# Attention phase: score evictions merged, query/key normalisation cut into parts, attend calls regrouped, and the placement of the row-sum reciprocals rearranged

A Trainium2 kernel in raw Bass, reviewed for correctness before it was run.

## The reference

~~~python
import numpy as np
import jax
import jax.numpy as jnp
def _softmax(x, axis=-1):
    return jax.nn.softmax(x, axis=axis)
def _gelu(x):
    return jax.nn.gelu(x, approximate=True)
def _silu(x):
    return jax.nn.silu(x)
def _sigmoid(x):
    return jax.nn.sigmoid(x)
def _layernorm(x, axis=-1, eps=1e-05):
    m = jnp.mean(x, axis=axis, keepdims=True)
    v = jnp.var(x, axis=axis, keepdims=True)
    return (x - m) / jnp.sqrt(v + eps)
def _scatter_add(tgt, idx, src, axis=0):
    return tgt.at[idx].add(src)
def _segment_sum(src, seg, n):
    return jax.ops.segment_sum(src, seg, n)
kernel_name = 'mk_macaron_d1_jaxref_r4_f2dfef'
def setup_inputs(seed: int=0):
    np.random.seed(seed)
    _w = jnp.asarray
    def _L0_attn_setup():
        import jax, jax.numpy as jnp
        import numpy as np
        B, N, DIM = (4, 256, 256)
        H, DH = (16, 64)
        NUM_MEM = 4
        TOPK = 64
        QK_SCALE = 10.0
        def l2norm(t, eps=1e-12):
            return t / jnp.clip(jnp.linalg.norm(t, axis=-1, keepdims=True), eps)
        key = jax.random.key(seed)
        ks = jax.random.split(key, 12)
        s = 0.02
        inp = {'x': jax.random.normal(ks[0], (B, N, DIM), dtype=jnp.float32), 'Wq': jax.random.normal(ks[1], (DIM, H * DH), dtype=jnp.float32) * s, 'Wk': jax.random.normal(ks[2], (DIM, H * DH), dtype=jnp.float32) * s, 'Wv': jax.random.normal(ks[3], (DIM, H * DH), dtype=jnp.float32) * s, 'W_pre_th': jax.random.normal(ks[4], (H, H), dtype=jnp.float32) * (1.0 / H) ** 0.5, 'W_post_th': jax.random.normal(ks[5], (H, H), dtype=jnp.float32) * (1.0 / H) ** 0.5, 'mem_k': jax.random.normal(ks[6], (H, NUM_MEM, DH), dtype=jnp.float32), 'mem_v': jax.random.normal(ks[7], (H, NUM_MEM, DH), dtype=jnp.float32), 'head_scale_params': jnp.ones((1, H, 1, 1), dtype=jnp.float32), 'Wg': jax.random.normal(ks[8], (DIM, H * DH), dtype=jnp.float32) * s, 'bg': jnp.ones((H * DH,), dtype=jnp.float32), 'Wo': jax.random.normal(ks[9], (H * DH, DIM), dtype=jnp.float32) * s}
        return inp
    _L0_attn_in = _L0_attn_setup()
    def _L0_ffn_setup():
        import jax, jax.numpy as jnp
        import numpy as np
        B, S, DIM = (4, 1024, 256)
        BASE_COUPLING = 0.1
        NUM_CYCLES = 3
        def _gelu(x):
            return jax.nn.gelu(x, approximate=False)
        def _coupling_net(h, w1, b1, w2, b2, w3, b3, w4, b4):
            h = _gelu(h @ w1 + b1)
            h = _gelu(h @ w2 + b2)
            h = _gelu(h @ w3 + b3)
            return jax.nn.sigmoid(h @ w4 + b4)
        def _global_net(h, w1, b1, w2, b2, w3, b3):
            h = _gelu(h @ w1 + b1)
            h = _gelu(h @ w2 + b2)
            return jax.nn.sigmoid(h @ w3 + b3)
        def _twist(x):
            o_r, o_i, p_r, p_i = jnp.split(x, 4, axis=-1)
            return jnp.concatenate([p_r, -p_i, -o_r, o_i], axis=-1)
        key = jax.random.key(seed)
        ks = jax.random.split(key, 9)
        d = DIM
        def w(k, fan_in, fan_out):
            return jax.random.normal(k, (fan_in, fan_out), dtype=jnp.float32) / np.sqrt(fan_in).astype(np.float32)
        inp = {'x': jax.random.normal(ks[0], (B, S, d), dtype=jnp.float32)}
        cn_dims = [(d, d), (d, d // 2), (d // 2, d // 4), (d // 4, 1)]
        for i, (a, b) in enumerate(cn_dims):
            inp[f'cn_w{i + 1}'] = w(ks[1 + i], a, b)
            inp[f'cn_b{i + 1}'] = jnp.zeros((b,), dtype=jnp.float32)
        gc_dims = [(d, d // 2), (d // 2, d // 4), (d // 4, 1)]
        for i, (a, b) in enumerate(gc_dims):
            inp[f'gc_w{i + 1}'] = w(ks[5 + i], a, b)
            inp[f'gc_b{i + 1}'] = jnp.zeros((b,), dtype=jnp.float32)
        inp['adaptive_range'] = jnp.full((1,), 0.2, dtype=jnp.float32)
        return inp
    _L0_ffn_in = _L0_ffn_setup()
    _d = {'L0_attn_x': _L0_attn_in['x'], 'L0_attn_Wq': _L0_attn_in['Wq'], 'L0_attn_Wk': _L0_attn_in['Wk'], 'L0_attn_Wv': _L0_attn_in['Wv'], 'L0_attn_W_pre_th': _L0_attn_in['W_pre_th'], 'L0_attn_W_post_th': _L0_attn_in['W_post_th'], 'L0_attn_mem_k': _L0_attn_in['mem_k'], 'L0_attn_mem_v': _L0_attn_in['mem_v'], 'L0_attn_head_scale_params': _L0_attn_in['head_scale_params'], 'L0_attn_Wg': _L0_attn_in['Wg'], 'L0_attn_bg': _L0_attn_in['bg'], 'L0_attn_Wo': _L0_attn_in['Wo'], 'L0_ffn_cn_w1': _L0_ffn_in['cn_w1'], 'L0_ffn_cn_b1': _L0_ffn_in['cn_b1'], 'L0_ffn_cn_w2': _L0_ffn_in['cn_w2'], 'L0_ffn_cn_b2': _L0_ffn_in['cn_b2'], 'L0_ffn_cn_w3': _L0_ffn_in['cn_w3'], 'L0_ffn_cn_b3': _L0_ffn_in['cn_b3'], 'L0_ffn_cn_w4': _L0_ffn_in['cn_w4'], 'L0_ffn_cn_b4': _L0_ffn_in['cn_b4'], 'L0_ffn_gc_w1': _L0_ffn_in['gc_w1'], 'L0_ffn_gc_b1': _L0_ffn_in['gc_b1'], 'L0_ffn_gc_w2': _L0_ffn_in['gc_w2'], 'L0_ffn_gc_b2': _L0_ffn_in['gc_b2'], 'L0_ffn_gc_w3': _L0_ffn_in['gc_w3'], 'L0_ffn_gc_b3': _L0_ffn_in['gc_b3'], 'L0_ffn_adaptive_range': _L0_ffn_in['adaptive_range']}
    _x0 = _d['L0_attn_x']
    _d['L0_attn_x'] = jax.random.normal(jax.random.fold_in(jax.random.key(seed), 1), (8, 512, 256), dtype=_x0.dtype)
    del _x0
    return _d
def reference(L0_attn_x, L0_attn_Wq, L0_attn_Wk, L0_attn_Wv, L0_attn_W_pre_th, L0_attn_W_post_th, L0_attn_mem_k, L0_attn_mem_v, L0_attn_head_scale_params, L0_attn_Wg, L0_attn_bg, L0_attn_Wo, L0_ffn_cn_w1, L0_ffn_cn_b1, L0_ffn_cn_w2, L0_ffn_cn_b2, L0_ffn_cn_w3, L0_ffn_cn_b3, L0_ffn_cn_w4, L0_ffn_cn_b4, L0_ffn_gc_w1, L0_ffn_gc_b1, L0_ffn_gc_w2, L0_ffn_gc_b2, L0_ffn_gc_w3, L0_ffn_gc_b3, L0_ffn_adaptive_range):
    def _L0_attn_ref(x, Wq, Wk, Wv, W_pre_th, W_post_th, mem_k, mem_v, head_scale_params, Wg, bg, Wo):
        import jax, jax.numpy as jnp
        import numpy as np
        B, N, DIM = (4, 256, 256)
        H, DH = (16, 64)
        NUM_MEM = 4
        TOPK = 64
        QK_SCALE = 10.0
        def l2norm(t, eps=1e-12):
            return t / jnp.clip(jnp.linalg.norm(t, axis=-1, keepdims=True), eps)
        b, n, _ = x.shape
        q = (x @ Wq).reshape(b, n, H, DH).transpose(0, 2, 1, 3)
        k = (x @ Wk).reshape(b, n, H, DH).transpose(0, 2, 1, 3)
        v = (x @ Wv).reshape(b, n, H, DH).transpose(0, 2, 1, 3)
        mk = jnp.broadcast_to(mem_k[None], (b, H, NUM_MEM, DH))
        mv = jnp.broadcast_to(mem_v[None], (b, H, NUM_MEM, DH))
        k = jnp.concatenate([mk, k], axis=2)
        v = jnp.concatenate([mv, v], axis=2)
        q = l2norm(q)
        k = l2norm(k)
        dots = jnp.einsum('bhid,bhjd->bhij', q, k) * QK_SCALE
        dots = jnp.einsum('hg,bgij->bhij', W_pre_th, dots)
        mask_value = -jnp.finfo(dots.dtype).max
        j = n + NUM_MEM
        col_pos = jnp.arange(j) - NUM_MEM
        causal = jnp.arange(n)[:, None] < col_pos[None, :]
        dots = jnp.where(causal[None, None], mask_value, dots)
        top = jax.lax.top_k(dots, TOPK)[0]
        vk = top[..., -1:]
        dots = jnp.where(dots < vk, mask_value, dots)
        attn = jax.nn.softmax(dots, axis=-1)
        attn = jnp.einsum('hg,bgij->bhij', W_post_th, attn)
        out = jnp.einsum('bhij,bhjd->bhid', attn, v)
        out = out * head_scale_params
        out = out.transpose(0, 2, 1, 3).reshape(b, n, H * DH)
        gates = x @ Wg + bg
        out = out * jax.nn.sigmoid(gates)
        return out @ Wo
    def _L0_ffn_ref(x, cn_w1, cn_b1, cn_w2, cn_b2, cn_w3, cn_b3, cn_w4, cn_b4, gc_w1, gc_b1, gc_w2, gc_b2, gc_w3, gc_b3, adaptive_range):
        import jax, jax.numpy as jnp
        import numpy as np
        B, S, DIM = (4, 1024, 256)
        BASE_COUPLING = 0.1
        NUM_CYCLES = 3
        def _gelu(x):
            return jax.nn.gelu(x, approximate=False)
        def _coupling_net(h, w1, b1, w2, b2, w3, b3, w4, b4):
            h = _gelu(h @ w1 + b1)
            h = _gelu(h @ w2 + b2)
            h = _gelu(h @ w3 + b3)
            return jax.nn.sigmoid(h @ w4 + b4)
        def _global_net(h, w1, b1, w2, b2, w3, b3):
            h = _gelu(h @ w1 + b1)
            h = _gelu(h @ w2 + b2)
            return jax.nn.sigmoid(h @ w3 + b3)
        def _twist(x):
            o_r, o_i, p_r, p_i = jnp.split(x, 4, axis=-1)
            return jnp.concatenate([p_r, -p_i, -o_r, o_i], axis=-1)
        global_context = x.mean(axis=1, keepdims=True)
        gf = _global_net(global_context, gc_w1, gc_b1, gc_w2, gc_b2, gc_w3, gc_b3)
        out = x
        for _ in range(NUM_CYCLES):
            tf = _coupling_net(out, cn_w1, cn_b1, cn_w2, cn_b2, cn_w3, cn_b3, cn_w4, cn_b4)
            combined = 0.7 * gf + 0.3 * tf
            coupling = BASE_COUPLING + adaptive_range * (combined - 0.5) * 2.0
            out = out + coupling * _twist(out)
        return out
    x = L0_attn_x
    x = x + 0.5 * _L0_ffn_ref(_layernorm(x, axis=-1), L0_ffn_cn_w1, L0_ffn_cn_b1, L0_ffn_cn_w2, L0_ffn_cn_b2, L0_ffn_cn_w3, L0_ffn_cn_b3, L0_ffn_cn_w4, L0_ffn_cn_b4, L0_ffn_gc_w1, L0_ffn_gc_b1, L0_ffn_gc_w2, L0_ffn_gc_b2, L0_ffn_gc_w3, L0_ffn_gc_b3, L0_ffn_adaptive_range)
    x = x + _L0_attn_ref(_layernorm(x, axis=-1), L0_attn_Wq, L0_attn_Wk, L0_attn_Wv, L0_attn_W_pre_th, L0_attn_W_post_th, L0_attn_mem_k, L0_attn_mem_v, L0_attn_head_scale_params, L0_attn_Wg, L0_attn_bg, L0_attn_Wo)
    x = x + 0.5 * _L0_ffn_ref(_layernorm(x, axis=-1), L0_ffn_cn_w1, L0_ffn_cn_b1, L0_ffn_cn_w2, L0_ffn_cn_b2, L0_ffn_cn_w3, L0_ffn_cn_b3, L0_ffn_cn_w4, L0_ffn_cn_b4, L0_ffn_gc_w1, L0_ffn_gc_b1, L0_ffn_gc_w2, L0_ffn_gc_b2, L0_ffn_gc_w3, L0_ffn_gc_b3, L0_ffn_adaptive_range)
    return x
_drawn_inputs = setup_inputs
def setup_inputs(seed=0):
    import zlib
    import numpy as np
    out = dict(_drawn_inputs(seed))
    spreads = {'L0_attn_head_scale_params': (1.0, 0.6),
     'L0_attn_bg': (1.0, 0.6),
     'L0_ffn_cn_b1': (0.0, 2.0),
     'L0_ffn_cn_b2': (0.0, 2.0),
     'L0_ffn_cn_b3': (0.0, 2.0),
     'L0_ffn_gc_b1': (0.0, 0.8),
     'L0_ffn_gc_b2': (0.0, 0.8)}
    factors = {'L0_attn_mem_k': 3.057,
     'L0_attn_Wg': 8.0,
     'L0_ffn_cn_w1': 6.332,
     'L0_ffn_cn_w2': 6.633,
     'L0_ffn_cn_w3': 5.318,
     'L0_ffn_cn_w4': 5.936,
     'L0_ffn_gc_w1': 8.0,
     'L0_ffn_gc_w2': 8.0,
     'L0_ffn_gc_w3': 4.821}
    for name, (base, spread) in spreads.items():
        noise = np.random.default_rng([zlib.crc32(name.encode()), seed]).standard_normal(out[name].shape)
        drawn = base * np.exp(spread * noise) if base else spread * noise
        out[name] = jnp.asarray(drawn.astype(out[name].dtype))
    for name, factor in factors.items():
        out[name] = (out[name] * factor).astype(out[name].dtype)
    return out
~~~

## The kernel before

This version passed the check below.

Parts that the change does not touch are left out, as marked.

~~~python
import concourse.bass as bass
from concourse import mybir
import math
from contextlib import ExitStack
F32 = mybir.dt.float32
ALU = mybir.AluOpType
ACT = mybir.ActivationFunctionType
AX = mybir.AxisListType
B, N, D = 8, 512, 256
H, DH, MEM, TOPK = 16, 64, 4, 64
CYCLES = 3
P = 128
TPB = N // P
TILES = B * TPB
IG = 8
GPT = P // IG
GPB = N // IG
PAIRS = H // 2
HD = H * DH
J = N + MEM
HALF = P // 2
SBUFS = 8
EBUFS = 6
RBUFS = 4
XBUFS = 6
GBUFS = 3
PROJECT_AT = 8
GATES_AT = (6, 6, 6, 6)
V0_AT = 4
V1_AT = 4
LAG = 6
RAWS = 6
RING = 16
REDO_SBUFS = 6
REDO_LAG = 4
FMAX = float(3.4028234663852886e38)
LN_EPS = 1e-5
QK_SCALE = 10.0
I32 = mybir.dt.int32
WINDOW = 16
PARTS = 4
SPLIT_FROM = 44
TARGET = TOPK - 0.5
DAMP = 0.775
MASKED = -FMAX / 2
FIRST_TOP = TOPK // IG - 1
# ... lines 47 to 61 left out
def ffn_phase(nc, tag, X, W, x_dram, out_dram, setup=None, ahead=(), reload=()):
    with ExitStack() as c:
        def sb(name, shape):
            return c.enter_context(nc.sbuf_tensor(f"{tag}_{name}", shape, F32))
        def sem(name):
            return c.enter_context(nc.semaphore(f"{tag}_{name}"))
# ... lines 68 to 71 left out
        ST = sb("state", [P, 2, B, N])
# ... lines 73 to 84 left out
        wide_bank = [c.enter_context(nc.psum_tensor(f"{tag}_wide{i}", [P, 2, 512], F32)) for i in range(2)]
        bank2 = c.enter_context(nc.psum_tensor(f"{tag}_bank2", [P, 512], F32))
        bank3 = c.enter_context(nc.psum_tensor(f"{tag}_bank3", [P, 512], F32))
        pair_out = c.enter_context(nc.psum_tensor(f"{tag}_pair_out", [P, 2, 512], F32))
# ... lines 89 to 108 left out
        NU = CYCLES * B
        STEPS = NU + 3
        G_STEPS = {3: (0, 0), 4: (0, 1), 5: (0, 2), 7: (1, 0), 8: (1, 1), 9: (1, 2)}
        QUAD = B // 2
# ... lines 113 to 124 left out
        def wide_free(pe, *u):
# ... lines 126 to 129 left out
            if what == "x":
                pe.wait_ge(state_in, 2 * j + 2)
            elif what == "w1":
                pe.wait_ge(h1_ready, 2 * j + 2)
            else:
# ... lines 135 to 157 left out
        def _(dve):
# ... lines 159 to 188 left out
            def offsets(h):
                cols = slice(QUAD * h, QUAD * h + QUAD)
                dve.wait_ge(g_act, 3 * h + 3)
                nc.vector.tensor_scalar(offs[:, cols], gth[:, cols], W.sgn_ar07[:, 0:1], W.sgn01[:, 0:1], ALU.mult,
# ... lines 193 to 401 left out
def place_weights(nc, ctx, W):
    def sb(name, shape):
        return ctx.enter_context(nc.sbuf_tensor(name, shape, F32))
# ... lines 405 to 434 left out
def place_wide_weights(nc, ctx, W, tag, a):
    for name, shape in (("cn_w1", [P, 2, 256]), ("cn_w2", [P, 2, P]), ("gc_w1", [P, 2, P])):
        W.wide[name] = ctx.enter_context(nc.sbuf_tensor(f"{tag}_{name}", shape, F32))
    W.cn_w1, W.cn_w2, W.gc_w1 = (W.wide[n] for n in ("cn_w1", "cn_w2", "gc_w1"))
    return [(W.wide[n][:, :, :], a[n].rearrange("(k p) n -> p k n", p=P)) for n in ("cn_w1", "cn_w2", "gc_w1")]
class Setup:
    def __init__(self, nc, c, W, a, x1_dram):
        def tmp(name, shape):
            return c.enter_context(nc.sbuf_tensor(name, shape, F32))
        def sem(name):
            return c.enter_context(nc.semaphore(name))
# ... lines 446 to 507 left out
        for r in range(P // IG):
            rows = slice(IG * r, IG * r + IG)
            self.second.append((self.wpre[rows, :], bcast(a["W_pre_th"], [[1, IG], [H, H]], r // IG * IG)))
            self.second.append((self.wpost[rows, :], bcast(a["W_post_th"], [[1, IG], [H, H]], r // IG * IG)))
            self.second.append((self.wrow[rows, :], bcast(a["W_pre_th"], [[H, IG], [1, H]], r // IG * IG * H)))
        self.ffn_loads, self.attn_loads = len(self.first), len(self.second)
        self.ffn_builds = 8
    def load_ffn(self, sp):
        with self.nc.allow_non_contiguous_dma("small constants, once"):
            for dst, src in self.first:
                sp.dma_start(dst, src).then_inc(self.ffn_in, 16)
    def load_attention(self, sp):
# ... lines 520 to 571 left out
    def build_attention(self, dve):
# ... lines 573 to 589 left out
        link(nc.vector.reduce_sum(self.spread2[:, :], self.wrow[:, :], axis=AX.X))
        ts(self.spread2[:, :], self.spread2[:, :], QK_SCALE * QK_SCALE / DH, 1e-24, ALU.mult,
           ALU.max).then_inc(self.spread_sq, 1)
        link(nc.vector.reduce_sum(own2[:, :], W.ident[:, :].rearrange("p (m k) -> p m k", k=IG), axis=AX.X))
# ... lines 594 to 617 left out
    def keep_memory(self, act, bank):
        act.wait_ge(self.mk_t, 1)
        self.nc.scalar.copy(self.W.memkT[:, :, :], bank[:, 0:H * MEM].rearrange("p (h m) -> p h m", m=MEM))
def group_width(n):
    return n % GPB * IG + IG + MEM
def attention_phase(nc, W, token_weights, a, x_dram, out_dram, again):
    with ExitStack() as c:
        def sb(name, shape, dtype=F32):
            return c.enter_context(nc.sbuf_tensor(name, shape, dtype))
        def sem(name):
            return c.enter_context(nc.semaphore(name))
        Wq, Wk, Wv, Wg = token_weights
        KT = sb("KT", [P, PAIRS, J])
        V = sb("V", [P, TPB + 1, HD])
        xnT = [sb(f"xnT{i}", [P, 2, MEM + P]) for i in range(2)]
        QT = sb("QT", [P, PAIRS, P])
# ... lines 634 to 641 left out
        ssq = sb("ssq", [P, 2, H])
        rn = sb("rn", [P, 2, H])
        SC = sb("SC", [P, IG, J])
        raw = [sb(f"raw{i}", [P, J]) for i in range(RAWS)]
        S = [sb(f"S{i}", [P, J]) for i in range(SBUFS)]
        near = [sb(f"near{i}", [P, J]) for i in range(2)]
        E = [sb(f"E{i}", [P, J]) for i in range(EBUFS)]
# ... lines 649 to 670 left out
        R = [sb(f"R{i}", [P, P]) for i in range(RBUFS)]
        PT = [sb(f"PT{i}", [P, TPB, H, HALF]) for i in range(2)]
        PTtail = sb("PTtail", [P, H, IG])
        def bank(name):
            return c.enter_context(nc.psum_tensor(name, [P, 512], F32))
        bankD = c.enter_context(nc.psum_tensor("bankD", [P, 2, 512], F32))
# ... lines 677 to 714 left out
        rn_ready = sem("rn_ready")
        qk_ready = sem("qk_ready")
        halo = sem("halo")
        tail_rows_zero = sem("tail_rows_zero")
        tk = sem("tk")
        flagged = sem("flagged")
        flag_sum = sem("flag_sum")
        block = c.enter_context(nc.Block())
        NT, NG, NU = TILES, TILES * GPT, 2 * TILES
        def half_width(u):
            return (u % (2 * TPB)) * HALF + HALF + MEM
        def wide(n):
            return min(group_width(n), 512)
        def is_wide(n):
            return group_width(n) > 512
        def score_steps(u, q):
            w = half_width(u)
            steps = [("s", u, q, min(w, 512))]
            if q == 3 and w > 512:
                steps.append(("s", u, "last", w - 512))
            return steps
        def score_all(u):
            return [s for q in range(4) for s in score_steps(u, q)]
        def two(what, j):
            return [(what, j, 0), (what, j, 1)]
        def values_at(t, g):
            if g == 14 and t % TPB in (1, 2):
                return ("v", t + 1)
            if g == 14 and t == NT - 1:
                return ("w", t)
            return None
        def early_values(t, g):
            return t % TPB == 0 and g == V0_AT or t % TPB == 1 and g == V1_AT
# ... lines 748 to 789 left out
        def pe_use(pe, u, emit):
            if before[u]:
                pe.wait_ge(D_read, before[u])
            emit().then_inc(D_full, 1)
        def act_use(act, u, emit):
            act.wait_ge(D_full, place[u] + 1)
            emit().then_inc(D_read, 1)
# ... lines 797 to 806 left out
        def ring(ns):
            return slice(ns[0] % RING, ns[-1] % RING + 1)
        def col(n):
            return slice(n % RING, n % RING + 1)
        def in_batch(ns):
            return slice(ns[0] % GPB, ns[-1] % GPB + 1)
        def parity(n):
            return n // GPB % 2
        def group(n):
            return slice(n % GPB, n % GPB + 1)
        @block.sync
        def _(sp):
            for t in range(XBUFS):
                sp.dma_start(xt[t][:, :], x_dram[t * P:(t + 1) * P, :]).then_inc(x_in[t], 16)
            for n in range(NG):
# ... lines 822 to 825 left out
                w = group_width(n)
                sp.dma_start(raw[n % RAWS][:, 0:w], SC[g:P:IG, :, 0:w]).then_inc(raw_in[n % RAWS], 16)
                t = n // GPT - 3
                if t >= 0 and n % GPT == 2:
# ... lines 830 to 840 left out
        def _(pe):
            def xT(j):
                def emit():
                    for k in range(2):
                        last = nc.tensor.transpose(bankD[:, 0, k * P:(k + 1) * P], xn[:, k * P:(k + 1) * P], W.ident[:, :])
                    return last
                pe.wait_ge(xn_ready, j + 1)
                pe_use(pe, ("xT", j, 0), emit)
            def tokens(j, what, w, cols=slice(MEM, MEM + P), rows=P):
                wait_read(pe, ("xT", j, 0))
                if what in "vw":
                    pe.wait_ge(halo, j + 1)
                x = xnT[j % 2]
                for half in range(2):
                    def emit():
                        for k in range(2):
                            last = nc.tensor.matmul(bankD[0:rows, half, :], x[:, k, cols],
                                                    w[:, k, half * 512:half * 512 + 512], start=k == 0, stop=k == 1)
                        return last
                    pe_use(pe, (what, j, half), emit)
            def gates(j):
                x = xnT[j % 2]
                for half in range(2):
                    def emit():
                        for q in range(4):
                            for k in range(2):
                                lo = (4 * half + q) * P
                                last = nc.tensor.matmul(bankD[:, half, q * P:(q + 1) * P], Wg[:, k, lo:lo + P],
                                                        x[:, k, MEM:MEM + P], start=k == 0, stop=k == 1)
                        return last
                    pe_use(pe, ("g", j, half), emit)
            def turn_qk(j, i, what):
                pe.wait_ge(qk_ready, 2 * j + i + 1)
                for half in range(2):
                    def emit():
                        for q in range(4):
                            lo = (4 * half + q) * P
                            last = nc.tensor.transpose(bankD[:, half, q * P:(q + 1) * P], qk[:, i, lo:lo + P],
                                                       W.ident[:, :])
                        return last
                    pe_use(pe, (what, j, half), emit)
            def score(u, q):
                t, hh = divmod(u, 2)
                wait_read(pe, ("kT", t, 1))
                if u == 0:
                    pe.wait_ge(kmem, 2)
                for s in score_steps(u, q):
                    def emit():
                        first, quarters = (512, range(4)) if s[2] == "last" else (0, (q,))
                        for i, quarter in enumerate(quarters):
                            for side_ in range(2):
                                for r in range(2):
                                    rows, cols = slice(64 * r, 64 * r + 64), slice(64 * side_, 64 * side_ + 64)
                                    pair = 4 * side_ + quarter
                                    last = nc.tensor.matmul(bankD[cols, r, i * s[3]:(i + 1) * s[3]],
                                                            QT[rows, pair, HALF * hh:HALF * hh + HALF],
                                                            KT[rows, pair, first:first + s[3]],
                                                            start=True, stop=True, skip_group_check=True)
                        return last
                    pe_use(pe, s, emit)
            def mix(n):
                pe.wait_ge(raw_in[n % RAWS], 16 * (n // RAWS + 1))
                if n >= 2:
                    pe.wait_ge(S_out, n - 1)
# ... lines 905 to 912 left out
            def turn(n):
# ... lines 914 to 927 left out
                last.then_inc(turned, 1)
            def attend(u, pairs):
                t, hh = divmod(u, 2)
                if pairs[0] == 0:
# ... lines 932 to 940 left out
                for pair in pairs:
                    for jb in range(blocks):
                        for lo in range(2):
                            h = 2 * pair + lo
                            last = nc.tensor.matmul(bankM[64 * lo:64 * lo + 64, pair * HALF:(pair + 1) * HALF],
                                                    V[:, slot(t - blocks + 1 + jb), h * DH:(h + 1) * DH], PT[u % 2][:, jb, h, :],
                                                    start=jb == 0, stop=jb == blocks - 1, skip_group_check=True)
                    if hh:
                        for lo in range(2):
                            h = 2 * pair + lo
                            last = nc.tensor.matmul(
                                bankM[64 * lo:64 * lo + 64, (pair + 1) * HALF - IG:(pair + 1) * HALF],
                                V[:, slot(t + 1), h * DH:(h + 1) * DH], PTtail[:, h, :],
                                start=False, stop=True, skip_group_check=True)
                if pairs[-1] == PAIRS - 1:
# ... lines 956 to 973 left out
            for n0 in range(0, NG + LAG, 2):
                t, g = divmod(n0, GPT)
                live, ahead = n0 < NG, t + 1 < NT
                if live:
# ... lines 978 to 984 left out
                    if early_values(t, g):
                        tokens(t, "v", Wv, slice(0, P))
                    if g == 6:
                        score(2 * t + 1, 3)
# ... lines 989 to 999 left out
                if live:
# ... lines 1001 to 1007 left out
                        turn_qk(t + 1, 1, "kT")
                    if g == 10 and ahead:
                        score(2 * t + 2, 0)
                    if g == 12 and ahead:
                        score(2 * t + 2, 2)
                    if g == gates_turn(t):
                        gates(t)
                    if values_at(t, g):
                        what, j = values_at(t, g)
                        if what == "v":
                            tokens(j, "v", Wv, slice(0, P))
                        else:
                            tokens(j, "w", Wv, slice(P, P + MEM), MEM)
                if g == PROJECT_AT and 2 <= t < NT:
                    project(t - 2)
                if t and g % 8 < 6:
                    attend(2 * t - 2 + g // 8, ((0, 1, 2), (3, 4, 5), (6, 7))[g % 8 // 2])
            attend(NU - 1, range(PAIRS))
            project(NT - 2)
            project(NT - 1)
            pe.wait_ge(flagged, B)
            nc.tensor.matmul(bankB[0][:, 0:B], W.ones[:, :], flag[:, :], start=True, stop=True).then_inc(flag_sum, 1)
        @block.scalar
        def _(act):
            def xT(j):
                if j >= 2:
                    wait_read(act, ("g", j - 2, 1))
                act_use(act, ("xT", j, 0), lambda: nc.scalar.copy(
                    xnT[j % 2][:, :, MEM:MEM + P], bankD[:, 0, 0:D].rearrange("p (k n) -> p k n", k=2)))
            def project_qk(j, i, what):
                if j:
                    act.wait_ge(D_full, place[f"{'qk'[i]}T", j - 1, 1] + 1)
                if 2 * j + i:
                    act.wait_ge(ssq_done, 2 * j + i)
                for half in range(2):
                    cols = slice(half * 512, half * 512 + 512)
                    act.wait_ge(D_full, place[what, j, half] + 1)
                    ins = nc.scalar.activation(qksq[:, cols], bankD[:, half, :], ACT.Square)
                    if half:
                        ins.then_inc(sq_done, 1)
                    act_use(act, (what, j, half), lambda: nc.scalar.copy(qk[:, i, cols], bankD[:, half, :]))
            def values(j, what, rows=P):
                at = slot(j + (what == "w"))
                if j > TPB:
                    act.wait_ge(attended, 2 * ((j - TPB - 1) // TPB * TPB + TPB))
                for half in range(2):
                    act_use(act, (what, j, half), lambda: nc.scalar.copy(
                        V[0:rows, at, half * 512:half * 512 + 512], bankD[0:rows, half, :]))
            def memory_values(j):
                wait_read(act, ("v", j, 1))
                if j:
                    act.wait_ge(attended, 2 * j)
                with nc.allow_non_contiguous_dma("64 columns a head"):
                    act.dma_start(V[0:MEM, slot(j), :].rearrange("m (h d) -> m h d", d=DH),
                                  a["mem_v"].rearrange("h m d -> m h d")).then_inc(mem_in, 16)
            def gates(j):
                if j >= GBUFS:
                    act.wait_ge(projected, j - GBUFS + 1)
                for half in range(2):
                    def emit():
                        for q in range(4):
                            pair = 4 * half + q
                            last = nc.scalar.activation(gate[j % GBUFS][:, pair, :], bankD[:, half, q * P:(q + 1) * P],
                                                        ACT.Tanh, bias=W.bgh[:, pair:pair + 1], scale=0.5)
                        return last
                    act_use(act, ("g", j, half), emit)
            def qT(j):
                for half in range(2):
                    act_use(act, ("qT", j, half), lambda: nc.scalar.copy(
                        QT[:, 4 * half:4 * half + 4, :].rearrange("p q (u i g) -> p (q u) i g", u=2, i=IG),
                        bankD[:, half, :].rearrange("p (q g i) -> p q i g", q=8, i=IG)))
            def kT(j):
                t = j % TPB
                for half in range(2):
                    act_use(act, ("kT", j, half), lambda: nc.scalar.copy(
                        KT[:, 4 * half:4 * half + 4, MEM + t * P:MEM + (t + 1) * P],
                        bankD[:, half, :].rearrange("p (q n) -> p q n", q=4)))
            def score(u, q):
                if q == 0 and u:
                    for n in range(IG * u - RAWS, IG * u):
                        act.wait_ge(raw_in[n % RAWS], 16 * (n // RAWS + 1))
                for s in score_steps(u, q):
                    if s[2] == "last":
                        act_use(act, s, lambda: nc.scalar.copy(
                            SC[:, :, 512:512 + s[3]].rearrange("p (q r) m -> p r q m", r=2),
                            bankD[:, :, 0:4 * s[3]].rearrange("p r (q m) -> p r q m", q=4)))
                    else:
                        act_use(act, s, lambda: nc.scalar.copy(SC[:, 2 * q:2 * q + 2, 0:s[3]], bankD[:, :, 0:s[3]]))
            def evict(n):
                act.wait_ge(mixed, n + 1)
                if n >= SBUFS:
                    act.wait_ge(E_ready, n - SBUFS + 1)
                src = bankB[n % 2][:, 0:wide(n)]
                if is_ranked(n):
                    if is_wide(n):
                        nc.scalar.activation(S[n % SBUFS][:, 512:J], bankT[:, P:P + MEM], ACT.Identity,
                                             bias=W.aim_first[:, group(n)])
                    nc.scalar.activation(S[n % SBUFS][:, 0:wide(n)], src, ACT.Identity,
                                         bias=W.aim_first[:, group(n)]).then_inc(S_out, 1)
                else:
                    nc.scalar.copy(S[n % SBUFS][:, 0:wide(n)], src).then_inc(S_out, 1)
            def count_below(n):
                act.wait_ge(S_out, n + 1)
# ... lines 1111 to 1129 left out
            def out_PT(n):
# ... lines 1131 to 1135 left out
                blocks, at = t % TPB + 1, n % IG * IG
                last = nc.scalar.copy(PT[u % 2][:, 0:blocks, :, at:at + IG],
                                      bankC[n % 2][:, 0:blocks * P].rearrange("p (j h i) -> p j h i", h=H, i=IG))
                if g == GPT - 1:
                    if t:
                        act.wait_ge(attended, 2 * t)
                    else:
                        act.wait_ge(tail_rows_zero, 1)
                    last = nc.scalar.copy(PTtail[0:MEM, :, :], bankT[0:MEM, 0:P].rearrange("p (h i) -> p h i", i=IG))
                last.then_inc(PT_out, 1)
            xT(0)
# ... lines 1147 to 1206 left out
        def _(pool):
# ... lines 1208 to 1210 left out
            def copy_halo(j):
                dst = xnT[j % 2][:, :, 0:MEM]
                if j >= 2:
                    wait_read(pool, ("v", j - 2, 1))
                if j == 0:
                    nc.gpsimd.memset(dst, 0.0).then_inc(halo, 1)
                else:
                    wait_read(pool, ("xT", j - 1, 0))
                    nc.gpsimd.tensor_copy(dst, xnT[1 - j % 2][:, :, P:P + MEM]).then_inc(halo, 1)
            def norm(j, i):
                pool.wait_ge(ssq_done, 2 * j + i + 1)
                nc.gpsimd.tensor_tensor(rn[:, i, :], ssq[:, i, :], W.neghalf[:, 0:H], ALU.pow).then_inc(rn_ready, 1)
                pool.wait_ge(rn_ready, 2 * j + i + 1)
                wait_read(pool, ("qk"[i], j, 1))
                v = qk[:, i, :].rearrange("p (h d) -> p h d", d=DH)
                nc.gpsimd.tensor_tensor(v, v, rn[:, i, :].unsqueeze(2).to_broadcast([P, H, DH]),
                                        ALU.mult).then_inc(qk_ready, 1)
            def mask(n):
                w = group_width(n)
                pool.wait_ge(S_out, n + 1)
                nc.gpsimd.tensor_tensor(S[n % SBUFS][:, w - IG:w], S[n % SBUFS][:, w - IG:w], W.diagmask[:, :],
                                        ALU.add).then_inc(masked, 1)
            def threshold(ns):
                cols, steps = ring(ns), in_batch(ns)
                pool.wait_ge(below_done, ranked_upto(ns[-1]))
                nc.gpsimd.tensor_tensor(moved[:, cols], below[:, cols], W.aim_slope[:, steps],
                                        ALU.mult).then_inc(thr_moved, len(ns))
                pool.wait_ge(thr_moved, ranked_upto(ns[-1]))
                nc.gpsimd.tensor_tensor(minus_thr[:, cols], moved[:, cols], W.aim_base[:, steps],
                                        ALU.add).then_inc(thr_ready, len(ns))
            def sides(ns):
                cols = ring(ns)
# ... lines 1243 to 1292 left out
        def _(dve):
# ... lines 1294 to 1313 left out
            def squares(j, i):
                dve.wait_ge(sq_done, 2 * j + i + 1)
                if j:
                    dve.wait_ge(rn_ready, 2 * (j - 1) + i + 1)
                chain(nc.vector.reduce_sum(ssq[:, i, :], qksq[:, :].rearrange("p (h d) -> p h d", d=DH), axis=AX.X))
                nc.vector.tensor_scalar(ssq[:, i, :], ssq[:, i, :], 1e-24, None, ALU.max).then_inc(ssq_done, 1)
            def gate_half(u):
                t, hh = divmod(u, 2)
                cols = slice(HALF * hh, HALF * hh + HALF)
                dve.wait_ge(attended, u + 1)
                wait_read(dve, ("g", t, 1))
# ... lines 1325 to 1335 left out
                    dve.wait_ge(nmax_ready, n - RING + 1)
                row = S[n % SBUFS][:, 0:group_width(n)]
                if is_ranked(n):
                    dve.wait_ge(thr_ready, ranked_upto(n))
                    nc.vector.tensor_scalar(row, row, minus_thr[:, col(n)], None, ALU.add, ALU.max,
                                            accum_out=rmax[:, col(n)]).then_inc(max_done, 1)
                else:
                    nc.vector.reduce_max(rmax[:, col(n)], row, axis=AX.X).then_inc(max_done, 1)
            def is_split(n):
                return n % GPB >= SPLIT_FROM
            def candidates(n):
                return cand[:, n % GPB - SPLIT_FROM, :]
            def searched(n):
                return candidates(n) if is_split(n) else near[n % 2][:, 0:group_width(n)]
            flipped, kept_sum = {}, {}
            def sides_pair(n0):
                ranked = ranked_in(n0)
                if ranked:
                    cols = ring(ranked)
                    dve.wait_ge(side_done, ranked_upto(ranked[-1]))
                    flipped[n0] = step(nc.vector.tensor_scalar(flip[:, cols], side[:, cols].bitcast(I32), 31, 0x7FFFFFFF,
                                                               ALU.arith_shift_right, ALU.bitwise_or))
            def invert_pair(n0):
                both = (n0, n0 + 1)
                dve.wait_ge(tk, kept_sum[n0])
                if n0 >= RING:
                    dve.wait_ge(R_ready, n0 - RING + 2)
                nc.vector.reciprocal(rinv[:, ring(both)], rsum[:, ring(both)]).then_inc(E_ready, 2)
            def select_pair(n0):
                both = (n0, n0 + 1)
                ranked = ranked_in(n0)
# ... lines 1367 to 1419 left out
            def mark_batch(i):
                kept = key[:, i % 2, FIRST_TOP:GPB]
                split = key[:, i % 2, SPLIT_FROM:GPB].unsqueeze(2).to_broadcast([P, GPB - SPLIT_FROM, PARTS])
                nc.vector.scalar_tensor_tensor(
                    out=near[0][:, 0:PARTS * (GPB - SPLIT_FROM)].rearrange("p (n q) -> p n q", q=PARTS), in0=cand[:, :, 7:8 * PARTS:8], scalar=1.0, in1=split, op0=ALU.mult,
# ... lines 1425 to 1434 left out
            ln_stats(0)
            ln_apply(0)
            squares(0, 0)
            squares(0, 1)
            ln_stats(1)
            ln_apply(1)
            for n in range(4):
                row_max(n)
            squares(1, 0)
            squares(1, 1)
            for n0 in range(0, NG, 2):
                t, g = divmod(n0, GPT)
                more = 2 <= n0 and n0 + 2 < NG
                if more:
                    row_max(n0 + 2)
                if n0:
                    invert_pair(n0 - 2)
                sides_pair(n0)
                if more:
                    row_max(n0 + 3)
                if g == 2 and t + 2 < NT:
                    ln_stats(t + 2)
                select_pair(n0)
                if g == 6 and t + 2 < NT:
                    ln_apply(t + 2)
                if g % 8 == 2 and t:
                    gate_half(2 * t - 2 + g // 8)
                if g == 14 and t + 2 < NT:
                    squares(t + 2, 0)
                if g == 6 and t >= 2:
                    residual(t - 2)
                if g == 0 and t and t + 1 < NT:
                    squares(t + 1, 1)
                if (n0 + 2) % GPB == 0:
                    mark_batch(n0 // GPB)
            invert_pair(NG - 2)
            gate_half(NU - 2)
            gate_half(NU - 1)
            residual(NT - 2)
# ... lines 1474 to 1476 left out
def redo_phase(nc, W, token_weights, a, x_dram, out_dram, again):
    with ExitStack() as c:
        def sb(name, shape):
            return c.enter_context(nc.sbuf_tensor(f"redo_{name}", shape, F32))
        Wq, Wk, Wv, Wg = token_weights
        KT = sb("KT", [P, PAIRS, J])
        V = sb("V", [P, TPB + 1, HD])
        xnT = [sb(f"xnT{i}", [P, 2, MEM + P]) for i in range(2)]
        Q = sb("Q", [P, GPT, PAIRS, 32])
# ... lines 1486 to 1493 left out
        ssq = sb("ssq", [P, 2, H])
        rn = sb("rn", [P, 2, H])
        raw = [sb(f"raw{i}", [P, J]) for i in range(2)]
        S = [sb(f"S{i}", [P, J]) for i in range(REDO_SBUFS)]
# ... lines 1498 to 1500 left out
        E = [sb(f"E{i}", [P, J]) for i in range(4)]
# ... lines 1502 to 1504 left out
        R = [sb(f"R{i}", [P, P]) for i in range(2)]
        PT = sb("PT", [P, TPB + 1, H, P])
        oT = sb("oT", [P, PAIRS, P])
        def bank(name):
            return c.enter_context(nc.psum_tensor(f"redo_{name}", [P, 512], F32))
        bankA = bank("bankA")
        bankB = [bank(f"bankB{i}") for i in range(2)]
        bankC = [bank(f"bankC{i}") for i in range(2)]
        bankD = [bank(f"bankD{i}") for i in range(2)]
        bankM = bank("bankM")
        LASTG = GPB - 1
# ... lines 1516 to 1526 left out
        def body(mode, b):
            first = mode == "first"
            with ExitStack() as cs:
                def sem(name):
                    if name not in counters:
                        counters[name] = c.enter_context(nc.semaphore(f"redo_{name}"))
# ... lines 1533 to 1562 left out
                rn_ready = sem("rn_ready")
                qk_ready = sem("qk_ready")
                halo = sem("halo")
                block = cs.enter_context(nc.Block())
                NT = 1 if first else TPB
                NG = NT * GPT
                D_uses = []
                for T in range(NT):
# ... lines 1571 to 1574 left out
                    if T % TPB == 0:
                        steps = [x for x in steps if x[0] != "v"]
                    if first or T:
                        D_uses += [(T, x) for x in steps]
                    if T % TPB == 0 and not first:
                        D_uses += [(T, "v0"), (T, "v1")]
                def full(j):
                    return j if first else j - 1
                def D_bank(j, step):
                    return 0 if step == "xT" else int(step[-1])
# ... lines 1585 to 1590 left out
                def pe_use(pe, j, step, emit):
                    i, k = D_index(j, step)
                    d = D_bank(j, step)
                    if k:
                        pe.wait_ge(D_read[d], k)
                    emit(bankD[d]).then_inc(D_full, 1)
                def act_use(act, j, step, emit, also=None):
                    i, k = D_index(j, step)
                    d = D_bank(j, step)
                    act.wait_ge(D_full, i + 1)
                    if also:
                        also(bankD[d])
                    emit(bankD[d]).then_inc(D_read[d], 1)
                def wait_read(eng, j, *steps):
                    for step in steps:
# ... lines 1606 to 1608 left out
                def x_loads(j):
                    return 16 * (j // TPB + (first or j % TPB > 0))
                def tpar(j):
                    return j % 2
# ... lines 1613 to 1627 left out
                def dve_ssq(dve, j, i):
                    dve.wait_ge(sq_done, 2 * full(j) + i + 1)
                    if full(j):
                        dve.wait_ge(rn_ready, 2 * (full(j) - 1) + i + 1)
                    chain(dve, nc.vector.reduce_sum(ssq[:, i, :], qksq[:, :].rearrange("p (h d) -> p h d", d=DH),
                                                    axis=AX.X))
                    nc.vector.tensor_scalar(ssq[:, i, :], ssq[:, i, :], 1e-24, None, ALU.max).then_inc(ssq_done, 1)
# ... lines 1635 to 1637 left out
                def pool_halo(pool, j):
                    dst = xnT[tpar(j)][:, :, 0:MEM]
                    if j % TPB == 0:
                        if j:
                            wait_read(pool, j - 1, "xT")
                        nc.gpsimd.memset(dst, 0.0).then_inc(halo, 1)
                    elif j == 1:
                        nc.gpsimd.tensor_copy(dst, xnT[0][:, :, P:P + MEM]).then_inc(halo, 1)
                    else:
                        wait_read(pool, j - 1, "xT")
                        nc.gpsimd.tensor_copy(dst, xnT[1 - tpar(j)][:, :, P:P + MEM]).then_inc(halo, 1)
                def pool_norm(pool, j, i):
                    pool.wait_ge(ssq_done, 2 * full(j) + i + 1)
                    nc.gpsimd.tensor_tensor(rn[:, i, :], ssq[:, i, :], W.neghalf[:, 0:H], ALU.pow).then_inc(rn_ready, 1)
                    pool.wait_ge(rn_ready, 2 * full(j) + i + 1)
                    wait_read(pool, j, f"{'qk'[i]}0", f"{'qk'[i]}1")
                    v = qk[:, i, :].rearrange("p (h d) -> p h d", d=DH)
                    nc.gpsimd.tensor_tensor(v, v, rn[:, i, :].unsqueeze(2).to_broadcast([P, H, DH]),
                                            ALU.mult).then_inc(qk_ready, 1)
                def pe_xT(pe, j):
                    pe.wait_ge(xn_ready, full(j) + 1)
# ... lines 1659 to 1664 left out
                    pe_use(pe, j, "xT", emit)
                def pe_tokens(pe, j, what, w, cols=slice(MEM, MEM + P), rows=P):
                    if first or j:
                        wait_read(pe, j, "xT")
                        if what in "vw":
# ... lines 1670 to 1689 left out
                def pe_turn(pe, j, i, what):
                    pe.wait_ge(qk_ready, 2 * full(j) + i + 1)
                    for half in range(2):
                        def emit(d):
# ... lines 1694 to 2136 left out
        def matrices():
            for name in ("mix_in", "zeroed", "built"):
                if name not in counters:
                    counters[name] = c.enter_context(nc.semaphore(f"redo_{name}"))
# ... lines 2141 to 2200 left out
def build(nc, a, out):
    x1_dram = nc.dram_tensor("x1", ((TILES + 1) * P, D), F32, kind="Internal").ap()
    x2_dram = nc.dram_tensor("x2", (TILES * P, D), F32, kind="Internal").ap()
    rows = "b n d -> (b n) d"
    with ExitStack() as ctx:
        W = Weights()
        place_weights(nc, ctx, W)
        names = ("Wq", "Wk", "Wv", "Wg")
        token_weights = [ctx.enter_context(nc.sbuf_tensor(n, [P, 2, HD], F32)) for n in names]
        with nc.sbuf_tensor("X_first", [P, TILES, D], F32) as X, ExitStack() as own:
# ... lines 2211 to 2214 left out
        again = ctx.enter_context(nc.sbuf_tensor("again", [P, B], I32))
        attention_phase(nc, W, token_weights, a, x1_dram, x2_dram, again)
        redo_phase(nc, W, token_weights, a, x1_dram, x2_dram, again)
        with nc.sbuf_tensor("X_last", [P, TILES, D], F32) as X, ExitStack() as own:
            ffn_phase(nc, "ffn2", X, W, x2_dram, out.rearrange(rows), reload=place_wide_weights(nc, own, W, "last", a))
NAMES = {'x': 'L0_attn_x', 'Wq': 'L0_attn_Wq', 'Wk': 'L0_attn_Wk', 'Wv': 'L0_attn_Wv', 'Wg': 'L0_attn_Wg',
# ... lines 2221 to 2227 left out
def kernel(**inputs):
# ... lines 2229 to 2234 left out
    for short, name in NAMES.items():
        arr = _np.ascontiguousarray(inputs[name])
        arrays[f"in_{name}_dram"] = arr
        aps[short] = nc.dram_tensor(f"in_{name}_dram", arr.shape, _mybir.dt.from_np(arr.dtype),
                                    kind="ExternalInput").ap()
    out = nc.dram_tensor("out_0_dram", (B, N, D), _mybir.dt.float32, kind="ExternalOutput").ap()
# ... lines 2241 to 2244 left out
~~~

## The change

The version reduces fixed cost and latency in the attention phase. Narrow score units put two or four head quarters into one pair of PSUM banks, so the Scalar engine evicts them with one copy. The Pool engine normalises q and k in four head slices. The attend matmuls run in two larger groups, and most row-sum reciprocals are issued straight after their pair is selected so that later stages can start earlier.

~~~diff
--- before.py
+++ after.py
@@ -27,8 +27,9 @@
 PROJECT_AT = 8
 GATES_AT = (6, 6, 6, 6)
 V0_AT = 4
 V1_AT = 4
+NORM_PARTS = 4
 LAG = 6
 RAWS = 6
 RING = 16
 REDO_SBUFS = 6
@@ -726,10 +727,14 @@
         def wide(n):
             return min(group_width(n), 512)
         def is_wide(n):
             return group_width(n) > 512
+        def quarters_a_step(u):
+            return 4 if 4 * half_width(u) <= 512 else 2 if 2 * half_width(u) <= 512 else 1
         def score_steps(u, q):
             w = half_width(u)
+            if q % quarters_a_step(u):
+                return []
             steps = [("s", u, q, min(w, 512))]
             if q == 3 and w > 512:
                 steps.append(("s", u, "last", w - 512))
             return steps
@@ -869,9 +874,9 @@
                                                         x[:, k, MEM:MEM + P], start=k == 0, stop=k == 1)
                         return last
                     pe_use(pe, ("g", j, half), emit)
             def turn_qk(j, i, what):
-                pe.wait_ge(qk_ready, 2 * j + i + 1)
+                pe.wait_ge(qk_ready, NORM_PARTS * (2 * j + i + 1))
                 for half in range(2):
                     def emit():
                         for q in range(4):
                             lo = (4 * half + q) * P
@@ -885,9 +890,9 @@
                 if u == 0:
                     pe.wait_ge(kmem, 2)
                 for s in score_steps(u, q):
                     def emit():
-                        first, quarters = (512, range(4)) if s[2] == "last" else (0, (q,))
+                        first, quarters = (512, range(4)) if s[2] == "last" else (0, range(q, q + quarters_a_step(u)))
                         for i, quarter in enumerate(quarters):
                             for side_ in range(2):
                                 for r in range(2):
                                     rows, cols = slice(64 * r, 64 * r + 64), slice(64 * side_, 64 * side_ + 64)
@@ -1019,10 +1024,10 @@
                         else:
                             tokens(j, "w", Wv, slice(P, P + MEM), MEM)
                 if g == PROJECT_AT and 2 <= t < NT:
                     project(t - 2)
-                if t and g % 8 < 6:
-                    attend(2 * t - 2 + g // 8, ((0, 1, 2), (3, 4, 5), (6, 7))[g % 8 // 2])
+                if t and 2 <= g % 8 < 6:
+                    attend(2 * t - 2 + g // 8, (range(4), range(4, 8))[g % 8 // 2 - 1])
             attend(NU - 1, range(PAIRS))
             project(NT - 2)
             project(NT - 1)
             pe.wait_ge(flagged, B)
@@ -1090,8 +1095,13 @@
                     if s[2] == "last":
                         act_use(act, s, lambda: nc.scalar.copy(
                             SC[:, :, 512:512 + s[3]].rearrange("p (q r) m -> p r q m", r=2),
                             bankD[:, :, 0:4 * s[3]].rearrange("p r (q m) -> p r q m", q=4)))
+                    elif quarters_a_step(u) > 1:
+                        k = quarters_a_step(u)
+                        act_use(act, s, lambda: nc.scalar.copy(
+                            SC[:, 2 * q:2 * q + 2 * k, 0:s[3]].rearrange("p (q r) m -> p r q m", r=2),
+                            bankD[:, :, 0:k * s[3]].rearrange("p r (q m) -> p r q m", q=k)))
                     else:
                         act_use(act, s, lambda: nc.scalar.copy(SC[:, 2 * q:2 * q + 2, 0:s[3]], bankD[:, :, 0:s[3]]))
             def evict(n):
                 act.wait_ge(mixed, n + 1)
@@ -1222,10 +1232,14 @@
                 nc.gpsimd.tensor_tensor(rn[:, i, :], ssq[:, i, :], W.neghalf[:, 0:H], ALU.pow).then_inc(rn_ready, 1)
                 pool.wait_ge(rn_ready, 2 * j + i + 1)
                 wait_read(pool, ("qk"[i], j, 1))
                 v = qk[:, i, :].rearrange("p (h d) -> p h d", d=DH)
-                nc.gpsimd.tensor_tensor(v, v, rn[:, i, :].unsqueeze(2).to_broadcast([P, H, DH]),
-                                        ALU.mult).then_inc(qk_ready, 1)
+                for part in range(NORM_PARTS):
+                    heads = slice(part * H // NORM_PARTS, (part + 1) * H // NORM_PARTS)
+                    nc.gpsimd.tensor_tensor(
+                        v[:, heads, :], v[:, heads, :],
+                        rn[:, i, heads].unsqueeze(2).to_broadcast([P, H // NORM_PARTS, DH]),
+                        ALU.mult).then_inc(qk_ready, 1)
             def mask(n):
                 w = group_width(n)
                 pool.wait_ge(S_out, n + 1)
                 nc.gpsimd.tensor_tensor(S[n % SBUFS][:, w - IG:w], S[n % SBUFS][:, w - IG:w], W.diagmask[:, :],
@@ -1347,8 +1361,10 @@
                 return cand[:, n % GPB - SPLIT_FROM, :]
             def searched(n):
                 return candidates(n) if is_split(n) else near[n % 2][:, 0:group_width(n)]
             flipped, kept_sum = {}, {}
+            def deferred(n0):
+                return n0 >= 0 and n0 % GPT in (4, 8, 12)
             def sides_pair(n0):
                 ranked = ranked_in(n0)
                 if ranked:
                     cols = ring(ranked)
@@ -1446,16 +1462,18 @@
                 t, g = divmod(n0, GPT)
                 more = 2 <= n0 and n0 + 2 < NG
                 if more:
                     row_max(n0 + 2)
-                if n0:
+                if deferred(n0 - 2):
                     invert_pair(n0 - 2)
                 sides_pair(n0)
                 if more:
                     row_max(n0 + 3)
                 if g == 2 and t + 2 < NT:
                     ln_stats(t + 2)
                 select_pair(n0)
+                if not deferred(n0):
+                    invert_pair(n0)
                 if g == 6 and t + 2 < NT:
                     ln_apply(t + 2)
                 if g % 8 == 2 and t:
                     gate_half(2 * t - 2 + g // 8)
~~~

## The check

The check is the build for the chip, then a run in the instruction-level simulator with its race detector on. The run must end, and the outputs must be finite and agree with the reference within bounds. The ways it can end:

A. it passes
B. a data race: two accesses to the same memory (SBUF, PSUM or DRAM) that nothing orders, a PSUM bank conflict among them
C. a semaphore race: a wait that different increments can meet, or an increment or clear that is not ordered with a wait and can change what the wait sees
D. deadlock or hang: instructions wait on each other for ever, whether the build finds the cycle, the simulator stops, or the run times out
E. NaN or inf turns up in an output or on the way
F. wrong values: finite, but they differ from the reference by more than the check allows
G. a read of memory that was never written or still holds another tile's data, or an access out of bounds
H. the build refuses the kernel: no space, an operand or instruction that the hardware rules do not allow, or a check of the builder such as low-precision accumulation
I. the chip stops the program with an error

## The review, before the run

**Reciprocals (least trusted).** Previously `invert_pair(n0 - 2)` ran one trip late, so the tail call `invert_pair(NG - 2)` after the loop was needed. Now a pair that is not deferred is inverted in its own trip, and `deferred` is true only for `n0 % GPT in (4, 8, 12)`.

NG is 32·16 = 512, so the last pair is n0 = 510, and 510 % 16 = 14. It is not deferred, so it is inverted inside the loop. The diff does not touch the tail `invert_pair(NG - 2)`, which therefore inverts pair 510 a second time. Every other pair is inverted exactly once, in ascending order.

The second call writes `rinv[:, ring(both)]`, columns 14 and 15, again. Its waits are `tk >= kept_sum[510]` and `R_ready >= 510 - 16 + 2 = 496`, and both already held for the first call. The first call raised E_ready to 512, which releases whichever engine builds R for groups 510 and 511.

That engine is likely not Vector; Vector guards reuse of these columns with `dve.wait_ge(R_ready, ...)`. Reusing the columns safely would need R_ready at 512, and nothing visible waits for that. Only `mark_batch(7)` lies between the two writes. It works on key, cand and near, and its visible part shows no wait on the R builder.

The rewrite of `rinv` is therefore unordered with the reads for 510 and 511. The values are identical, so results would survive, but a race detector should object. E_ready ends at 514. Its waits are monotone and one engine increments it in order, so no hang or semaphore ambiguity follows.

**Earlier inversion elsewhere.** `kept_sum[n0]` is set by `select_pair(n0)`, which now directly precedes the call. R_ready is needed for n0-15, whose E_ready was given many trips before. No cycle found.

**Score packing.** `half_width` is 68, 132, 196, 260, … over u % 8. Packing is 4 (272 columns), 2 (264), 2 (392), then 1. All fit in 512 columns, and the 516-wide unit stays at 1, so the "last" step is unaffected.

Each matmul is a complete K=64 product with `start=True`, on disjoint columns. Bank r goes with row half r, as in the existing "last" step. Clearing written-bits across the bank is harmless because nothing accumulates.

The copy maps quarter i, bank r to head 2(q+i)+r through `"p (q r) m -> p r q m"`, which matches the old layout. The raw_in wait at `q == 0` still precedes the first SC write.

Skipped steps return `[]`. The hidden use list and the SP wait must go through `score_steps` or `score_all(u)[-1]`. A hidden `score_steps(u, 3)[-1]` would fail at build, which is a small risk.

**Normalisation.** Four slices of four heads cover all 16. qk_ready gains 4 per (j, i), and `turn_qk` waits `NORM_PARTS * (2*j + i + 1)`, so the counts agree. The rn_ready count is unchanged. qk is overwritten only after the transposes complete, through D_full. The redo phase has its own qk_ready and norm.

**Attend.** At g % 8 = 2 and 4 the index `g % 8 // 2 - 1` gives 0 and 1, so all eight pairs run once. `pairs[0]` and `pairs[-1]` work on a range. The group still ends at g % 8 = 4, so `attended` rises in the same trip as before.

Vector's `gate_half` at g = 2 waits for the PE trip at g = 4. That trip turns groups up to 16t-1, and E_ready has by then reached 16t+4. The second half needs 16t+8 at g = 10, which is also already given. No deadlock. Within bankM each pair finishes its accumulation, including the tail, before the next start.

**Numerics.** The arithmetic is the same and no reductions are reordered. The repeated reciprocal is not in place, so it is idempotent.

Chances: A 17%, B 68%, C 2%, D 3%, E 1%, F 2%, G 1%, H 5%, I 1%.

Forecast: B

## The result

The version failed with a data race.

~~~text
RaceCondition: Single-core race (core 0)
WRITE(rinv) without proper synchronization with prior op READ(rinv) which is Pool instruction #2922, but this WRITE is only synchronized with Pool instructions through #2919.
Prior Instruction I-30205 :  PL TensorScalarPtr wait:S[turned]>=507 out=[dt.float32@R2_set:[[128, 128], [1, 128]]] in=[dt.float32@mixpost_set:[[128, 128], [1, 128]], dt.float32@rinv_set+14:[[16, 128], [1, 1]], 1] op0=AluOpType.mult reverse0=False op1=AluOpType.mult reverse1=False apply_transpose=False is_tensor_scalar_addr=False is_scalar_tensor_tensor=False is_tensor_tensor_scan=False negate_second_output=False  update:S[R_ready]++1
Current Instruction I-42593 : DVE Reciprocal out=[dt.float32@rinv_set+14:[[16, 128], [1, 2]]] in=[dt.float32@rsum_set+14:[[16, 128], [1, 2]]]  update:S[E_ready]+=2
~~~

## The repair

A later version passed the same check. Against the failing version:

~~~diff
--- before.py
+++ after.py
@@ -1479,19 +1479,18 @@
                     gate_half(2 * t - 2 + g // 8)
                 if g == 14 and t + 2 < NT:
                     squares(t + 2, 0)
                 if g == 6 and t >= 2:
                     residual(t - 2)
                 if g == 0 and t and t + 1 < NT:
                     squares(t + 1, 1)
                 if (n0 + 2) % GPB == 0:
                     mark_batch(n0 // GPB)
-            invert_pair(NG - 2)
             gate_half(NU - 2)
             gate_half(NU - 1)
             residual(NT - 2)
             residual(NT - 1)
             dve.wait_ge(flag_sum, 1)
             nc.vector.tensor_scalar(again[:, :], bankB[0][:, 0:B], P - 0.5, None, ALU.is_lt).then_inc(tk, 1)
 def redo_phase(nc, W, token_weights, a, x_dram, out_dram, again):
     with ExitStack() as c:
         def sb(name, shape):
~~~

## Why

The fault is a pair of calls that no longer fit together. The change adds, after `select_pair(n0)`:

```
if not deferred(n0):
    invert_pair(n0)
```

It keeps the old call after the loop, `invert_pair(NG - 2)`. Before the change every pair was inverted one trip late, so the last pair needed that tail call.

**Count.** NG is TILES · GPT = 32 · 16 = 512, so the last trip has n0 = 510. `deferred` holds for `n0 % GPT in (4, 8, 12)`, and 510 % 16 = 14. Pair 510 is therefore inverted inside the loop, then again by the tail call. The loop makes 256 calls, one per pair, and the tail makes a 257th. E_ready ends at 514 instead of 512.

**Order of events.**

1. In the last trip Vector writes `rinv[:, ring(both)]`. 510 % RING = 14, so the columns are 14 and 15. E_ready rises to 512.
2. Pool is then free to build R for groups 510 and 511 from those columns.
3. Vector runs `mark_batch(7)`, leaves the loop and issues the second reciprocal to the same two columns.
4. Its guards are `dve.wait_ge(tk, kept_sum[n0])` and `dve.wait_ge(R_ready, n0 - RING + 2)`. The second is R_ready >= 496. Both were already met by the first call.

The guard on R_ready protects the columns against readers from the previous turn of the ring. It says nothing about the readers of groups 510 and 511, which would need R_ready at 512.

**The message.** The write is a Reciprocal on `rinv_set+14` with two columns and `S[E_ready]+=2`, which is `invert_pair`. The read is a Pool multiply taking column 14 as its scalar, with output in R2.

Column 14 means n % 16 = 14. Its wait is turned >= 507, and 510 - RBUFS + 1 = 507, so n = 510. An earlier candidate such as n = 494 cannot wait for 507 turned groups if Pool builds R in order. The only reciprocal on column 14 that can follow the read for 510 is the tail call. The tool found Vector ordered with Pool only through #2919, while the read is #2922.

**The repair.** It deletes one line, `invert_pair(NG - 2)`. Pair 510 is still inverted in the loop, so nothing is lost. The second write no longer exists and E_ready ends at 512. This is a cure and not a silencing, because the redundant instruction is gone.

The repaired version passed with the rest of the change in place. The packed score steps, NORM_PARTS, the regrouped `attend` calls and the `deferred` rule itself are therefore not at fault.

**Not settled.** The Pool code that builds R is left out, so its wait on E_ready and the reading of its turned wait as the guard on the four R buffers are inferred. The report names only the read for column 14. Column 15, for group 511, should have the same conflict, but no message shows it.

## On a chip

Probably no visible harm: the second reciprocal reads the same `rsum` columns and writes the same values over `rinv`, and the surplus E_ready count only exceeds its visible waits. This rests on the code shown; no run on a chip is shown. The Trainium skill, "Trainium Architecture — The Big Picture", does call unsynchronised access to the same memory by two engines a real hazard, so the same ordering with a changed value could give wrong numbers.

## The review in hindsight

The review was right in both letter and place. The deciding step was "510 % 16 = 14. It is not deferred, so it is inverted inside the loop", set beside the tail call that the diff leaves alone.

It then compared the guard the second call has, `R_ready >= 510 - 16 + 2 = 496`, with the 512 that reuse would need, and it checked that only `mark_batch(7)` stands between the two writes. The tool's read of column 14 and its E_ready update of two agree with that account.

The review did not name the reading engine. It only took the reader not to be Vector; the message says Pool. That gap did not affect the forecast. Its closing of the packing, normalisation and attend suspicions is borne out by the repaired version, which kept all three and passed.

## What to carry to other kernels

When a step of a software pipeline moves from one trip late to its own trip, recheck the prologue and the epilogue: a drain call after the loop may now repeat the last item. Count the calls per item and the final semaphore value against the number of items; here 257 calls and 514 stood against 256 and 512. A reuse guard written for the previous turn of a ring does not protect a second write to the same slot in the same turn. A rewrite with identical values is still a race for the detector.
